# A change to a kernel

A Trainium2 kernel in Tile. Each change is traced through the code before it is run; then its result is given, and at the end why.

## The inputs

From the reference program:

~~~python
kernel_name = 'mk_adj_resnorm_d2_adj_512_0dd8aa'
def setup_inputs(seed: int = 0):
    np.random.seed(seed)
    _w = jnp.asarray
    def _rec_inputs():
        import jax
        import jax.numpy as jnp
        _gk = jax.random.key(seed)
        x = -0.0005207 + 1.001 * jax.random.normal(jax.random.fold_in(_gk, 1), (4096, 512), jnp.float32)
        _a = jax.random.bernoulli(jax.random.fold_in(_gk, 2), 0.00390625, (4096, 4096))
        _a = jnp.logical_or(_a, jnp.swapaxes(_a, -1, -2))
        _a = jnp.logical_or(_a, jnp.eye(4096, dtype=bool))
        _af = _a.astype(jnp.float32)
        adj = _af
        return x, adj
    x, adj = _rec_inputs()
    def _L0_gnn_setup():
        import jax, jax.numpy as jnp
        import numpy as np
        N, F, FH, H = (4096, 512, 64, 8)
        ALPHA = 0.2
        key = jax.random.key(seed)
        ks = jax.random.split(key, 6)
        X = jax.random.normal(ks[0], (N, F), dtype=jnp.float32)
        A = (jax.random.uniform(ks[1], (N, N)) < 0.02).astype(jnp.float32)
        glorot_w = (2.0 / (F + FH)) ** 0.5
        glorot_a = (2.0 / (FH + 1)) ** 0.5
        W = jax.random.normal(ks[2], (H, F, FH), dtype=jnp.float32) * glorot_w
        a_self = jax.random.normal(ks[3], (H, FH), dtype=jnp.float32) * glorot_a
        a_neigh = jax.random.normal(ks[4], (H, FH), dtype=jnp.float32) * glorot_a
        b = jnp.zeros((H, FH), dtype=jnp.float32)
        return {'X': X, 'A': A, 'W': W, 'a_self': a_self, 'a_neigh': a_neigh, 'b': b}
    _L0_gnn_all = _L0_gnn_setup()
    _L0_gnn_in = {k: v for k, v in _L0_gnn_all.items() if k in ('W', 'a_self', 'a_neigh', 'b', )}
    del _L0_gnn_all
    def _L1_gnn_setup():
        import jax, jax.numpy as jnp
        import numpy as np
        N = 4096
        DIM_IN = 512
        DIM_Q = 512
        DIM_K = 512
        N_GRAPHS = 32
        key = jax.random.key(seed)
        ks = jax.random.split(key, 9)
        x = jax.random.normal(ks[0], (N, DIM_IN), dtype=jnp.float32)
        b = jax.random.normal(ks[1], (N, N), dtype=jnp.float32)
        edge_encoding = jax.random.normal(ks[2], (N, N), dtype=jnp.float32)
        ptr = jnp.arange(N_GRAPHS + 1, dtype=jnp.int64) * (N // N_GRAPHS)
        s_in = 1.0 / np.sqrt(DIM_IN)
        Wq = jax.random.normal(ks[3], (DIM_Q, DIM_IN), dtype=jnp.float32) * s_in
        bq = jnp.zeros((DIM_Q,), dtype=jnp.float32)
        Wk = jax.random.normal(ks[4], (DIM_K, DIM_IN), dtype=jnp.float32) * s_in
        bk = jnp.zeros((DIM_K,), dtype=jnp.float32)
        Wv = jax.random.normal(ks[5], (DIM_K, DIM_IN), dtype=jnp.float32) * s_in
        bv = jnp.zeros((DIM_K,), dtype=jnp.float32)
        return {'x': x, 'b': b, 'edge_encoding': edge_encoding, 'ptr': ptr, 'Wq': Wq, 'bq': bq, 'Wk': Wk, 'bk': bk, 'Wv': Wv, 'bv': bv}
    _L1_gnn_all = _L1_gnn_setup()
    _L1_gnn_in = {k: v for k, v in _L1_gnn_all.items() if k in ('ptr', 'Wq', 'bq', 'Wk', 'bk', 'Wv', 'bv', )}
    del _L1_gnn_all
    return {
        "x": x,
        "adj": adj,
        "L0_gnn_W": _L0_gnn_in["W"],
        "L0_gnn_a_self": _L0_gnn_in["a_self"],
        "L0_gnn_a_neigh": _L0_gnn_in["a_neigh"],
        "L0_gnn_b": _L0_gnn_in["b"],
        "L1_gnn_ptr": _L1_gnn_in["ptr"],
        "L1_gnn_Wq": _L1_gnn_in["Wq"],
        "L1_gnn_bq": _L1_gnn_in["bq"],
        "L1_gnn_Wk": _L1_gnn_in["Wk"],
        "L1_gnn_bk": _L1_gnn_in["bk"],
        "L1_gnn_Wv": _L1_gnn_in["Wv"],
        "L1_gnn_bv": _L1_gnn_in["bv"],
    }
~~~

## The kernel

This version passes the check below. Parts that the changes do not touch are left out, as marked.

~~~python
import math
from contextlib import ExitStack
import concourse.bass as bass
import concourse.tile as tile
from concourse import mybir
from concourse.bass import ts
from concourse.masks import make_identity
from concourse._compat import with_exitstack
F32 = mybir.dt.float32
BF16 = mybir.dt.bfloat16
I32 = mybir.dt.int32
AF = mybir.ActivationFunctionType
OP = mybir.AluOpType
AX = mybir.AxisListType
PSUM = bass.MemoryType.PSUM
DRAM = bass.MemoryType.DRAM
P = 128
ALPHA = 0.2
EPS = 1e-5
OFF_MASK = -1000000.0
LOWEST = -3.4e38
def row_bcast(v, n):
    return bass.AP(tensor=v.tensor, offset=v.offset, ap=[[0, P], [1, n]])
# ... lines 24 to 41 left out
):
    nc = tc.nc
    N, F = x.shape
    H, _, FH = W.shape
    NT = N // P
    FC = F // P
    NPTR = ptr.shape[0]
    G = 4
    GF = G * FH
    NG = H // G
    HALF = N // 2
    scale = 1.0 / float(F) ** 0.5
    const = ctx.enter_context(tc.tile_pool(name="const", bufs=1))
    small = ctx.enter_context(tc.tile_pool(name="small", bufs=4))
    dram = ctx.enter_context(tc.tile_pool(name="dram", bufs=1, space=DRAM))
    h_d = dram.tile([N, GF * (NG - 1)], F32, name="h_d")
    x1_d = dram.tile([N, F], F32, name="x1_d")
    qT_d = dram.tile([F, N], F32, name="qT_d")
    ident = const.tile([P, P], F32, name="ident")
    make_identity(nc, ident)
    neg_half = const.tile([P, 1], F32, name="neg_half")
    nc.gpsimd.memset(neg_half, -0.5)
    def layernorm(dst, src):
        stats = small.tile([P, 6], F32, name="stats")
        nc.vector.bn_stats(stats, src)
        mv = small.tile([P, 2], F32, name="mv")
        nc.vector.bn_aggr(mv, stats)
        ve = small.tile([P, 1], F32, name="ve")
        nc.gpsimd.tensor_scalar_add(ve, mv[:, 1:2], EPS)
        rstd = small.tile([P, 1], F32, name="rstd")
        nc.gpsimd.tensor_tensor(rstd, ve, neg_half, OP.pow)
        nc.vector.tensor_scalar(dst, src, mv[:, 0:1], rstd, op0=OP.subtract, op1=OP.mult)
    def evacuate(i, dst, src):
        if i % 4 == 3:
            nc.vector.tensor_copy(dst, src)
        else:
            nc.scalar.copy(dst, src)
    gcol = const.tile([P, NT], F32, name="gcol")
    with tc.tile_pool(name="ids", bufs=1) as ids:
        p_i = ids.tile([P, NPTR], I32, name="p_i")
        nc.sync.dma_start(p_i, row_bcast(ptr, NPTR))
        p_f = ids.tile([P, NPTR], F32, name="p_f")
        nc.vector.tensor_copy(p_f, p_i)
        n_i = ids.tile([P, NT], I32, name="n_i")
        nc.gpsimd.iota(n_i, pattern=[[P, NT]], base=0, channel_multiplier=1)
        n_f = ids.tile([P, NT], F32, name="n_f")
# ... lines 88 to 93 left out
    with tc.tile_pool(name="head", bufs=1) as head, tc.tile_pool(
        name="xin", bufs=2
    ) as xin, tc.tile_pool(name="arow", bufs=3) as arow, tc.tile_pool(
        name="work", bufs=3
    ) as work, tc.tile_pool(name="pt", bufs=3) as ptp, tc.tile_pool(
        name="ps_t", bufs=3, space=PSUM
    ) as ps_t, tc.tile_pool(name="ps_o", bufs=2, space=PSUM) as ps_o:
        for g in range(NG):
            h0 = g * G
            w_sb = head.tile([P, FC, G, FH], F32, name="w_sb")
# ... lines 104 to 108 left out
            for name, v in (("as_b", a_self), ("an_b", a_neigh), ("b_b", b)):
                vecs[name] = head.tile([P, G, FH], F32, name=name)
# ... lines 111 to 114 left out
            feats = head.tile([P, NT, G, FH], F32, name="feats")
            s_col = head.tile([P, NT, G], F32, name="s_col")
            s_col2 = head.tile([P, NT, G], F32, name="s_col2")
            t_row = head.tile([P, G, N], F32, name="t_row")
            for j in range(NT):
                xt = xin.tile([P, F], F32, name="xt")
                nc.sync.dma_start(xt, x[ts(j, P), :])
                pt = ps_t.tile([P, FC, P], F32, name="ps_tr")
                for c in range(FC):
                    nc.tensor.transpose(pt[:, c, :], xt[:, ts(c, P)], ident)
                xT = xin.tile([P, FC, P], F32, name="xT")
                nc.scalar.copy(xT, pt)
                pf = ps_o.tile([P, GF], F32, name="ps_acc")
# ... lines 128 to 136 left out
                prod = xin.tile([P, G, FH], F32, name="prod")
                nc.vector.tensor_mul(prod, feats[:, j], vecs["as_b"])
                nc.vector.tensor_reduce(s_col[:, j, :], prod, AX.X, OP.add)
                prod = xin.tile([P, G, FH], F32, name="prod")
                nc.vector.tensor_mul(prod, feats[:, j], vecs["an_b"])
                t_col = small.tile([P, G], F32, name="t_col")
                nc.vector.tensor_reduce(t_col, prod, AX.X, OP.add)
                pb = ps_t.tile([P, G, P], F32, name="ps_tr")
# ... lines 145 to 150 left out
            for i in range(NT):
                a_half = []
                for q in range(2):
                    a_q = arow.tile([P, HALF], F32, name="a_q")
# ... lines 155 to 157 left out
                if g == NG - 1:
                    xt = xin.tile([P, F], F32, name="xt")
                    nc.sync.dma_start(xt, x[ts(i, P), :])
                    hp = xin.tile([P, GF * (NG - 1)], F32, name="hp")
                    nc.sync.dma_start(hp, h_d[ts(i, P), :])
                sums = small.tile([P, G], F32, name="sums")
                acc = ps_o.tile([P, G, FH], F32, name="ps_acc")
                for h in range(G):
                    d = work.tile([P, N], F32, name="d")
                    mx = small.tile([P, 2], F32, name="mx")
# ... lines 168 to 179 left out
                    nm = small.tile([P, 1], F32, name="nm")
# ... lines 181 to 184 left out
                    for k in range(NT // 8):
                        pt = ps_t.tile([P, 8, P], F32, name="ps_tr")
                        for u in range(8):
                            nc.tensor.transpose(pt[:, u, :], d[:, ts(8 * k + u, P)], ident)
                        pT = ptp.tile([P, 8, P], F32, name="pT")
# ... lines 190 to 199 left out
                rs = small.tile([P, G], F32, name="rs")
                nc.vector.reciprocal(rs, sums)
                o = xin.tile([P, G, FH], F32, name="o")
# ... lines 203 to 217 left out
    keep = ctx.enter_context(tc.tile_pool(name="keep", bufs=1))
    kT = keep.tile([P, FC, N], F32, name="kT")
    v_sb = keep.tile([P, NT, F], F32, name="v_sb")
    grow = keep.tile([P, N], BF16, name="grow")
    with tc.tile_pool(name="wts", bufs=1) as wts, tc.tile_pool(
        name="prep", bufs=3
    ) as prep, tc.tile_pool(name="x1T", bufs=2) as x1Tp, tc.tile_pool(
        name="ps_p", bufs=3, space=PSUM
    ) as ps_p, tc.tile_pool(name="ps_m", bufs=4, space=PSUM) as ps_m:
        wT = {}
        for name, w in (("k", Wk), ("v", Wv), ("q", Wq)):
            wT[name] = wts.tile([P, FC, F], F32, name="wT_" + name)
            for c in range(FC):
                wn = prep.tile([P, F], F32, name="xn")
                nc.sync.dma_start(wn, w[ts(c, P), :])
                pw = ps_p.tile([P, FC, P], F32, name="ps_tr")
# ... lines 234 to 236 left out
        bk_c = wts.tile([P, FC], F32, name="bk_c")
        bq_c = wts.tile([P, FC], F32, name="bq_c")
# ... lines 239 to 241 left out
        bv_b = wts.tile([P, F], F32, name="bv_b")
        nc.sync.dma_start(bv_b, row_bcast(bv, F))
        for k in range(NT // 4):
            pg = ps_p.tile([P, 4, P], F32, name="ps_tr")
# ... lines 246 to 251 left out
        for blk in range(NT // 4):
            x1T = x1Tp.tile([P, FC, 4, P], F32, name="x1T")
            for u in range(4):
                xn = prep.tile([P, F], F32, name="xn")
                nc.sync.dma_start(xn, x1_d[ts(4 * blk + u, P), :])
                px = ps_p.tile([P, FC, P], F32, name="ps_tr")
# ... lines 258 to 260 left out
            for c in range(FC):
                pk = ps_m.tile([P, 4 * P], F32, name="ps_mm")
# ... lines 263 to 273 left out
            for c in range(FC):
                pq = ps_m.tile([P, 4 * P], F32, name="ps_mm")
# ... lines 276 to 283 left out
                qs = prep.tile([P, 4 * P], F32, name="qs")
                nc.vector.tensor_scalar(
                    qs, pq, bq_c[:, c : c + 1], scale, op0=OP.add, op1=OP.mult
                )
                nc.gpsimd.dma_start(qT_d[ts(c, P), ts(blk, 4 * P)], qs)
            for u in range(4):
                pv = ps_m.tile([P, F], F32, name="ps_mm")
# ... lines 291 to 299 left out
    CH = 1024
    NB = 512
    with tc.tile_pool(name="rows", bufs=2) as rows, tc.tile_pool(
        name="score", bufs=2
    ) as score, tc.tile_pool(name="pt1", bufs=2) as ptp, tc.tile_pool(
        name="ps_s", bufs=2, space=PSUM
    ) as ps_s, tc.tile_pool(name="ps_t1", bufs=2, space=PSUM) as ps_t, tc.tile_pool(
        name="ps_o1", bufs=2, space=PSUM
    ) as ps_o:
        for i in range(NT):
            gi = gcol[:, i : i + 1]
            qT = rows.tile([P, FC, P], F32, name="qT")
            nc.sync.dma_start(qT, qT_d[:, ts(i, P)].rearrange("(c p) n -> p c n", p=P))
            x1t = rows.tile([P, F], F32, name="x1t")
            nc.sync.dma_start(x1t, x1_d[ts(i, P), :])
            s = score.tile([P, N], F32, name="s")
            mx = small.tile([P, N // NB], F32, name="mx1")
            a_c = None
            for n in range(N // NB):
                r = (n * NB) % CH
                if r == 0:
                    a_c = rows.tile([P, CH], F32, name="a_c")
                    nc.sync.dma_start(a_c, adj[ts(i, P), n * NB : n * NB + CH])
                pq = ps_s.tile([P, NB], F32, name="ps_qk")
# ... lines 324 to 332 left out
                sn = s[:, ts(n, NB)]
                nc.vector.scalar_tensor_tensor(sn, gn, gi, pq, op0=OP.is_equal, op1=OP.mult)
                w = rows.tile([P, NB], F32, name="w")
                nc.vector.tensor_scalar(
                    w, gn, gi, 2.0 - 2.0 * OFF_MASK, op0=OP.is_equal, op1=OP.mult
                )
                nc.vector.scalar_tensor_tensor(
                    w, w, 2.0 * OFF_MASK, a_c[:, r : r + NB], op0=OP.add, op1=OP.mult
                )
                nc.vector.tensor_tensor_reduce(
                    sn, sn, w, 1.0, LOWEST, OP.add, OP.max, mx[:, n : n + 1]
                )
            nm = small.tile([P, 1], F32, name="nm1")
            nc.vector.tensor_reduce(nm, mx, AX.X, OP.max, negate=True)
            den = small.tile([P, 1], F32, name="den")
            nc.scalar.activation(s, s, AF.Exp, bias=nm, scale=1.0, accum_out=den)
            nc.vector.scalar_tensor_tensor(s, grow, gi, s, op0=OP.is_equal, op1=OP.mult)
            po = ps_o.tile([P, F], F32, name="ps_pv")
            for k in range(NT // 8):
                pt = ps_t.tile([P, 8, P], F32, name="ps_tr")
                for u in range(8):
                    nc.tensor.transpose(pt[:, u, :], s[:, ts(8 * k + u, P)], ident)
                pT = ptp.tile([P, 8, P], F32, name="pT1")
# ... lines 356 to 361 left out
            rd = small.tile([P, 1], F32, name="rd")
            nc.vector.reciprocal(rd, den)
            y = rows.tile([P, F], F32, name="y")
            nc.vector.scalar_tensor_tensor(y, po, rd, x1t, op0=OP.mult, op1=OP.add)
            layernorm(y, y)
            nc.gpsimd.dma_start(out[ts(i, P), :], y)
F32R = mybir.dt.float32r
def broadcast_rows(v, parts, n):
    return bass.AP(tensor=v.tensor, offset=v.offset, ap=[[0, parts], [1, n]])
@with_exitstack
def adjacency_streamed_path(
    ctx: ExitStack,
    tc: tile.TileContext,
    flag: bass.AP,
# ... lines 376 to 389 left out
):
    nc = tc.nc
    N, F = x.shape
    H, _, FH = W.shape
    NT = N // P
    FC = F // P
    PR = H // 2
    FP = 2 * FH
    BIG = 2.0**60
    C = 1024
    CT = C // P
    NCH = N // C
    HB = C // 2
    CK = 1024
    NPTR = ptr.shape[0]
    scale = 1.0 / float(F) ** 0.5
    S_MAX = 30.0
    P_MAX = math.exp((1.0 - ALPHA) * S_MAX)
    ctx.enter_context(tc.manual_schedule(engines={mybir.EngineType.PE}))
    const = ctx.enter_context(tc.tile_pool(name="fconst", bufs=1))
    first_pass = ExitStack()
    early = first_pass.enter_context(tc.tile_pool(name="early", bufs=1, side="right"))
    small = ctx.enter_context(tc.tile_pool(name="fsmall", bufs=3))
    dram = ctx.enter_context(tc.tile_pool(name="fdram", bufs=1, space=DRAM))
    g_d = dram.tile([PR, NT // 4, P, 4 * FP], F32, name="g_d")
    f_d = dram.tile([PR, NT // 4, P, 4 * 2 * FP], F32, name="f_d")
    pu_d = dram.tile([2 * H, N], F32, name="pu_d")
    at_d = dram.tile([NCH, NT, P, C], F32, name="at_d")
    hs_d = dram.tile([N, FP * (PR - 1)], F32, name="hs_d")
    ident = const.tile([P, P], F32, name="ident_f")
    make_identity(nc, ident)
    NE = 6 * H
    comb = const.tile([P, 2, 2 * H + 1], F32, name="comb")
    for q in range(2):
        for k in range(2):
            lo = 64 * q + 3 * H * k
            nc.vector.tensor_reduce(
                comb[:, q, k * H : (k + 1) * H],
                ident[:, lo : lo + 3 * H].rearrange("p (i h) -> p h i", i=3),
                AX.X,
                OP.add,
            )
        nc.vector.tensor_copy(comb[:, q, 2 * H :], ident[:, 64 * q + NE : 64 * q + NE + 1])
    nc.vector.tensor_scalar_mul(comb[:, :, :H], comb[:, :, :H], 2.0)
    nc.vector.tensor_scalar_mul(comb[:, :, H : 2 * H], comb[:, :, H : 2 * H], -1.0)
    neg_half = const.tile([P, 1], F32, name="neg_half_f")
    nc.gpsimd.memset(neg_half, -0.5)
    neg_half_4 = const.tile([P, 4], F32, name="neg_half_4")
    nc.gpsimd.memset(neg_half_4, -0.5)
    neg_quarter = const.tile([P, 1], F32, name="neg_quarter")
    nc.gpsimd.memset(neg_quarter, -0.25)
    ones_col = const.tile([P, 1], F32, name="ones_col")
    nc.gpsimd.memset(ones_col, 1.0)
    ident_b = const.tile([P, P], BF16, name="ident_b")
    nc.vector.tensor_copy(ident_b, ident)
    stack = const.tile([P, 2 * H], F32, name="stack")
    nc.vector.tensor_reduce(
        stack,
        ident.rearrange("p (c k) -> p k c", c=FC)[:, : 2 * H, :],
        AX.X,
        OP.add,
    )
    d_all = const.tile([P, NT, H], F32, name="d_all")
    pu_all = const.tile([P, NT, 2, H], F32, name="pu_all")
    p_all, u_all = pu_all[:, :, 0, :], pu_all[:, :, 1, :]
    n0 = const.tile([P, NT], F32, name="n0")
    nb_all = const.tile([P, NT, H], F32, name="nb_all")
    e_all = early.tile([P, NT, 2, H], F32, name="e_all")
    e_b = const.tile([P, NT, H, 6], BF16, name="e_b")
    e_p = early.tile([P, NT, 64], BF16, name="e_p")
    nc.vector.memset(e_p, 0.0)
    nc.vector.memset(e_p[:, :, NE : NE + 1], 1.0)
    z_all = const.tile([P, NT, H], F32, name="z_all")
    binp = const.tile([P, N * N // (P * CK)], F32, name="binp")
    S_col = const.tile([P, PR], F32, name="S_col")
    def layernorm_coefficients(srcs):
        n = len(srcs)
        stats = small.tile([P, n, 6], F32, name="stats_f")
        mv = small.tile([P, n, 2], F32, name="mv_f")
        for u, src in enumerate(srcs):
            nc.vector.bn_stats(stats[:, u, :], src)
            nc.vector.bn_aggr(mv[:, u, :], stats[:, u, :])
        rstd = small.tile([P, n], F32, name="rstd_f")
        nc.gpsimd.tensor_scalar_add(rstd, mv[:, :, 1], EPS)
        nc.gpsimd.tensor_tensor(rstd, rstd, neg_half_4[:, :n], OP.pow)
        nmr = small.tile([P, n], F32, name="nmr_f")
        nc.gpsimd.tensor_tensor(nmr, mv[:, :, 0], rstd, OP.mult)
        nc.gpsimd.tensor_scalar_mul(nmr, nmr, -1.0)
        return rstd, nmr
    gfp = ctx.enter_context(tc.tile_pool(name="gs", bufs=2))
    fsp = ctx.enter_context(tc.tile_pool(name="fs", bufs=2))
    atp = ctx.enter_context(tc.tile_pool(name="at", bufs=6))
    qp = ctx.enter_context(tc.tile_pool(name="q", bufs=6))
    sgp = ctx.enter_context(tc.tile_pool(name="marks", bufs=9))
    rowp = ctx.enter_context(tc.tile_pool(name="rows_f", bufs=2))
    urowp = ctx.enter_context(tc.tile_pool(name="urows", bufs=1))
    evp = ctx.enter_context(tc.tile_pool(name="ev", bufs=1))
    hp_ = ctx.enter_context(tc.tile_pool(name="hout", bufs=1))
    ckp = ctx.enter_context(tc.tile_pool(name="ck", bufs=2))
    ps0 = ctx.enter_context(tc.tile_pool(name="ps_misc", bufs=1, space=PSUM))
    banks = [ps0]
    def misc(shape, dtype=F32):
        banks.append(banks.pop(0))
        return banks[-1].tile(shape, dtype, name="ps_m")
# ... lines 494 to 496 left out
    pools["adj"] = first_pass.enter_context(tc.tile_pool(name="adjp", bufs=2, side="right"))
    def load_adjacency(c, j):
        a_b = pools["adj"].tile([P, CT, 4 * P], BF16, name="a_bf")
        a_bs[c, j] = a_b
        return nc.gpsimd.dma_start(
            a_b, adj[ts(c, C), j * P : (j + 4) * P].rearrange("(t p) n -> p t n", p=P)
        )
    with tc.tile_pool(name="setup1", bufs=1, side="right") as one, tc.tile_pool(
        name="setup2", bufs=2, side="right"
    ) as two, tc.tile_pool(name="setup3", bufs=3, side="right") as three, tc.tile_pool(
        name="xtp", bufs=4, side="right"
    ) as xtp, tc.tile_pool(name="ps_setup", bufs=7, space=PSUM) as pss:
        NB = NT // 4
        xts, xTs, sts = {}, {}, {}
        def load_rows(k):
            xts[k] = []
            for u in range(4):
                xt = xtp.tile([P, F], F32, name="xt_f")
                nc.sync.dma_start(xt, x[ts(4 * k + u, P), :])
                xts[k].append(xt)
        load_rows(0)
        w_sb = one.tile([P, FC, H * FH], F32, name="w_sb_f")
# ... lines 519 to 523 left out
        a_b2 = two.tile([P, PR, 2, FP], F32R, name="fst").bitcast(F32)
# ... lines 525 to 531 left out
        b_row = one.tile([P, H * FH], F32, name="b_row")
        nc.sync.dma_start(b_row, broadcast_rows(b, P, H * FH))
        b_col = one.tile([P, PR], F32, name="b_col")
# ... lines 535 to 538 left out
        wa = one.tile([P, FC, 32], F32, name="wa")
        nc.vector.memset(wa, 0.0)
        for c in range(FC):
            for k in range(2):
                prod = three.tile([P, H, FH], F32, name="fb")
                nc.vector.tensor_mul(
                    prod, w_sb[:, c].rearrange("p (h o) -> p h o", h=H), a_b2[:, k]
                )
                nc.vector.tensor_reduce(wa[:, c, k * H : (k + 1) * H], prod, AX.X, OP.add)
        xs = one.tile([P, FC, NB], F32, name="xs")
        def turn_rows(k):
            xT = xTs[k] = two.tile([P, FC, 4, P], F32, name="xT_f")
            for c in range(FC):
                pt = pss.tile([P, 4, P], F32, name="ps_set")
                for u in range(4):
                    nc.tensor.transpose(pt[:, u, :], xts[k][u][:, ts(c, P)], ident)
                nc.scalar.activation(
                    xT[:, c], pt, AF.Identity, accum_out=xs[:, c, k : k + 1]
                )
        def scores(k):
            ps = pss.tile([P, 4 * P], F32, name="ps_set")
            for c in range(FC):
                nc.tensor.matmul(
                    ps[32 * c : 32 * c + 32, :],
                    wa[:, c, :],
                    xTs[k][:, c].rearrange("p u n -> p (u n)"),
                    start=True,
                    stop=True,
                )
            st = sts[k] = one.tile([P, 4 * P], F32, name="st")
            nc.scalar.copy(st, ps)
        def exponentials(k):
            blk = slice(4 * k, 4 * k + 4)
            pts = pss.tile([P, 4, 2, H], F32, name="ps_set")
            for u in range(4):
                nc.tensor.matmul(
                    pts[:, u].rearrange("p k h -> p (k h)"),
                    sts[k][:, ts(u, P)],
                    stack,
                    start=(u == 0),
                    stop=True,
                    skip_group_check=True,
                )
            s_c, t_c = pts[:, :, 0, :], pts[:, :, 1, :]
            nc.scalar.activation(e_all[:, blk, 1, :], t_c, AF.Exp)
            nc.scalar.activation(e_all[:, blk, 0, :], t_c, AF.Exp, scale=ALPHA)
            nc.scalar.activation(d_all[:, blk, :], t_c, AF.Exp, scale=ALPHA - 1.0)
            nc.scalar.activation(u_all[:, blk, :], s_c, AF.Exp, scale=-ALPHA)
            nc.scalar.activation(p_all[:, blk, :], s_c, AF.Exp, scale=1.0 - ALPHA)
            nc.vector.tensor_scalar_mul(nb_all[:, blk, :], d_all[:, blk, :], -BIG)
            eb = e_b[:, blk]
            for i in range(2):
                src = e_all[:, blk, i, :]
                rest = small.tile([P, 4, H], F32, name="rest")
                nc.vector.tensor_copy(eb[:, :, :, 3 * i], src)
                nc.vector.tensor_sub(rest, src, eb[:, :, :, 3 * i])
                nc.vector.tensor_copy(eb[:, :, :, 3 * i + 1], rest)
                nc.vector.tensor_sub(eb[:, :, :, 3 * i + 2], rest, eb[:, :, :, 3 * i + 1])
            ep = e_p[:, :, :NE].rearrange("p j (m h) -> p j h m", h=H)
            nc.vector.tensor_copy(ep[:, blk], eb)
            for i, v in ((0, -2.0), (1, 2.0)):
                part = e_b[:, blk, :, 3 * i : 3 * i + 3]
                nc.vector.tensor_scalar_mul(part, part, v)
            j = 4 * k + 3
            nc.vector.tensor_scalar_mul(e_b[:, j, 1::2, :], e_b[:, j, 1::2, :], 0.5)
            for i, v in ((0, 0.5), (1, 0.0)):
                half = ep[:, j, 1::2, 3 * i : 3 * i + 3]
                nc.vector.tensor_scalar_mul(half, half, v)
        def rows_of_exponentials(k):
            pr = pss.tile([2 * H, 4, P], F32, name="ps_set")
            for u in range(4):
                nc.tensor.transpose(
                    pr[:, u, :], pu_all[:, 4 * k + u].rearrange("p k h -> p (k h)"), ident
                )
            row = one.tile([2 * H, 4 * P], F32, name="pu_row")
            nc.scalar.copy(row, pr.rearrange("p u n -> p (u n)"))
            nc.gpsimd.dma_start(pu_d[:, ts(k, 4 * P)], row)
        def features(k, u):
            pf = pss.tile([P, H * FH], F32, name="ps_set")
            for c in range(FC):
                nc.tensor.matmul(
                    pf, xTs[k][:, c, u, :], w_sb[:, c, :], start=(c == 0), stop=(c == FC - 1)
                )
            fb = three.tile([P, H, FH], F32, name="fb")
            nc.vector.tensor_add(fb.rearrange("p h o -> p (h o)"), pf, b_row)
            return fb
        def scaled_features(k, u, fb):
            j = 4 * k + u
            gst = two.tile([P, PR, 2, FH], F32, name="gst")
            nc.vector.tensor_tensor(
                gst.rearrange("p r h o -> p (r h) o"),
                fb,
                e_all[:, j, 1, :, None].to_broadcast([P, H, FH]),
                OP.mult,
            )
            fst = two.tile([P, PR, 2, FP], F32R, name="fst")
            fr = fb.rearrange("p (r h) o -> p r (h o)", h=2)
            nc.scalar.activation(fst[:, :, 0, :], fr, AF.Copy, scale=-1.0)
            nc.vector.scalar_tensor_tensor(
                fst[:, :, 1, :],
                fr,
                -1.0,
                fst[:, :, 0, :].bitcast(F32),
                op0=OP.mult,
                op1=OP.subtract,
            )
            for dst, n, src in (
                (g_d, FP, gst.rearrange("p r h o -> p r (h o)")),
                (f_d, 2 * FP, fst.rearrange("p r s n -> p r (s n)").bitcast(F32)),
            ):
                nc.gpsimd.dma_start(dst[:, k, :, ts(u, n)].rearrange("r p n -> p r n"), src)
        turn_rows(0)
        for k in range(NB):
# ... lines 652 to 670 left out
            rows_of_exponentials(k)
            if k + 1 < NB:
                exponentials(k + 1)
            if k in (4, 5):
                tc.keep_in_program_order(load_adjacency(0, 4 * (k - 4)))
        xsum = one.tile([P, FC], F32, name="xsum")
        nc.vector.tensor_reduce(xsum, xs, AX.X, OP.add)
        pS = pss.tile([P, PR], F32, name="ps_set")
        for r in range(PR):
# ... lines 680 to 687 left out
        nc.vector.scalar_tensor_tensor(
            S_col, b_col, float(N), pS, op0=OP.mult, op1=OP.add
        )
    psa = ctx.enter_context(tc.tile_pool(name="ps_acc_f", bufs=1, space=PSUM))
    dens = psa.tile([P, HB], F32, name="dens")
    nc.vector.memset(dens, 0.0)
    okp = const.tile([P, 1], F32, name="okp")
    tot = const.tile([1, 2], F32, name="tot")
    def kind_of_scores(lp):
        ok = lp.tile([P, 5], F32, name="ok")
        ext = lp.tile([P, 5], F32, name="ext")
        for i, (v, op) in enumerate(
            ((p_all, OP.max), (d_all, OP.max), (p_all, OP.min), (d_all, OP.min))
        ):
            rows = lp.tile([P, NT], F32, name="rows")
            nc.vector.tensor_reduce(rows, v, AX.X, op)
            nc.vector.tensor_reduce(ext[:, i : i + 1], rows, AX.X, op)
        nc.vector.tensor_reduce(ext[:, 4:5], n0, AX.X, OP.min)
        nc.vector.tensor_scalar(ok[:, 0:2], ext[:, 0:2], P_MAX, None, op0=OP.is_le)
        nc.vector.tensor_scalar(ok[:, 2:4], ext[:, 2:4], 1.0 / P_MAX, None, op0=OP.is_ge)
        nc.vector.tensor_scalar(ok[:, 4:5], ext[:, 4:5], N / 2.0, None, op0=OP.is_ge)
        nc.vector.tensor_reduce(okp, ok, AX.X, OP.add)
    def kind_of_graphs(lp):
        p_i = lp.tile([NPTR, 1], I32, name="p_if")
        nc.sync.dma_start(p_i, ptr[:, None])
        p_f = lp.tile([NPTR, 1], F32, name="p_ff")
        nc.vector.tensor_copy(p_f, p_i)
        n_i = lp.tile([NPTR, 2, NT], I32, name="n_if")
        nc.gpsimd.iota(n_i, pattern=[[P - 1, 2], [P, NT]], base=0, channel_multiplier=0)
        n_f = lp.tile([NPTR, 2, NT], F32, name="n_ff")
        nc.vector.tensor_copy(n_f, n_i)
        nc.vector.tensor_scalar(n_f, n_f, p_f, None, op0=OP.is_ge)
        yield 0.0
        pg = misc([1, 2 * NT])
# ... lines 722 to 724 left out
        gid = lp.tile([1, 2, NT], F32, name="gid")
        nc.vector.tensor_copy(gid.rearrange("p a b -> p (a b)"), pg)
        same = lp.tile([1, NT], F32, name="same")
        nc.vector.tensor_tensor(same, gid[:, 0, :], gid[:, 1, :], OP.is_equal)
        new = lp.tile([1, NT], F32, name="new")
        nc.vector.memset(new, 1.0)
        nc.vector.tensor_tensor(new[:, 1:], gid[:, 0, 1:], gid[:, 1, : NT - 1], OP.not_equal)
        nc.vector.tensor_mul(same, same, new)
        nc.vector.tensor_reduce(tot[:, 0:1], same, AX.X, OP.add)
        yield 0.3
    def kind_of_inputs(lp):
        bad = lp.tile([P, 2], F32, name="bad")
        nc.vector.tensor_reduce(bad[:, 0:1], binp, AX.X, OP.add)
        nc.vector.tensor_scalar(bad[:, 1:2], bad[:, 0:1], 0.0, None, op0=OP.is_le)
        nc.vector.tensor_add(okp, okp, bad[:, 1:2])
        yield 0.0
        pk = misc([1, 1])
        nc.tensor.matmul(pk, okp, ones_col, start=True, stop=True)
        nc.vector.tensor_add(tot[:, 1:2], tot[:, 0:1], pk)
        nc.vector.tensor_scalar(tot[:, 0:1], tot[:, 1:2], 6.0 * P + NT - 0.5, None, op0=OP.is_lt)
        nc.vector.tensor_copy(flag, tot[:, 0:1])
        yield 0.3
    L1 = {}
    def weights_of_layer_1(keep, wp):
        L1["M"] = keep.tile([P, FC, F], F32, name="M_sb")
        L1["wvT"] = keep.tile([P, FC, F], F32, name="wvT")
        L1["zb"] = keep.tile([P, FC], F32, name="zb")
        L1["ub"] = keep.tile([P, F], F32, name="ub")
        L1["cb"] = keep.tile([P, 1], F32, name="cb")
        L1["bv"] = keep.tile([P, F], F32, name="bv_row")
        nc.sync.dma_start(L1["bv"], broadcast_rows(bv, P, F))
        cols = {}
        for name, v in (("q", bq), ("k", bk)):
            cols[name] = wp.tile([P, FC], F32, name="b_" + name)
# ... lines 759 to 763 left out
        for name, w in (("q", Wq), ("k", Wk), ("v", Wv)):
            ws[name] = wp.tile([P, FC, F], F32, name="w_" + name)
# ... lines 766 to 768 left out
        for m in range(FC):
            pm = misc([P, F])
            for o in range(FC):
# ... lines 772 to 777 left out
                )
            nc.scalar.mul(L1["M"][:, m, :], pm, scale)
            yield 3.7
        for o in range(FC):
# ... lines 782 to 788 left out
        for m in range(FC):
            for o in range(FC):
# ... lines 791 to 796 left out
                )
        nc.scalar.mul(L1["zb"], pz, scale)
        yield 2.0
        pu = misc([P, F])
        pc = misc([P, 1])
        kb = wp.tile([P, FC, P], F32, name="kb")
        nc.vector.tensor_copy(kb, cols["k"][:, :, None].to_broadcast([P, FC, P]))
        for dst, rhs in ((pu, ws["q"]), (pc, cols["q"][:, :, None])):
            for o in range(FC):
                nc.tensor.matmul(
                    dst, kb[:, o, :], rhs[:, o, :], start=(o == 0), stop=(o == FC - 1)
                )
        nc.scalar.mul(L1["ub"], pu, scale)
        nc.scalar.mul(L1["cb"], pc, scale)
        yield 4.5
    def layer_1(blk, x1b, lp, lp1, lp2):
        x1T = lp2.tile([P, FC, 4 * P], F32, name="x1T")
# ... lines 814 to 818 left out
        a4 = lp1.tile([P, 4, P], F32, name="a4")
# ... lines 820 to 827 left out
        off = small.tile([P, 4], F32, name="off")
        rr = small.tile([P, 4], F32, name="rr")
        yield 2.5
        zT = lp1.tile([P, FC, 4 * P], F32, name="zT")
        for c in range(FC):
            pz = misc([P, 4 * P])
            for f in range(FC):
# ... lines 835 to 840 left out
                )
            nc.scalar.activation(zT[:, c, :], pz, AF.Identity, bias=L1["zb"][:, c : c + 1])
            if c == 1:
                for u in range(4):
                    nc.scalar.activation(
                        a4[:, u, :], a4[:, u, :], AF.Copy, scale=2.0, accum_out=off[:, u : u + 1]
                    )
                    xu = lp1.tile([P, F], F32, name="xu")
                    nc.vector.tensor_tensor_reduce(
                        xu, x1b[:, u, :], L1["ub"], 1.0, 0.0, OP.mult, OP.add, rr[:, u : u + 1]
                    )
                nc.gpsimd.tensor_scalar(off, off, 0.5, -float(P), op0=OP.mult, op1=OP.add)
                nc.gpsimd.tensor_add(off, off, n0[:, 4 * blk : 4 * blk + 4])
                nc.gpsimd.tensor_scalar(rr, rr, L1["cb"], None, op0=OP.add)
            if c % 2:
                yield 7.2
        pq = misc([P, 4, P])
        ns = lp1.tile([P, 4, P], F32, name="ns")
        nm = small.tile([P, 4], F32, name="nm_f")
        for u in range(4):
            for f in range(FC):
                nc.tensor.matmul(
                    pq[:, u, :],
                    zT[:, f, ts(u, P)],
                    x1T[:, f, ts(u, P)],
                    start=(u == 0 and f == 0),
                    stop=(f == FC - 1),
                    skip_group_check=True,
                )
        for u in range(4):
            nc.vector.tensor_tensor_reduce(
# ... lines 872 to 875 left out
                -LOWEST,
                OP.add,
                OP.min,
                nm[:, u : u + 1],
            )
        nc.gpsimd.tensor_sub(nm, nm, rr)
        nc.gpsimd.tensor_scalar(nm, nm, 0.0, None, op0=OP.min)
        eb = small.tile([P, 4], F32, name="eb")
        nc.gpsimd.tensor_add(eb, nm, rr)
        den = small.tile([P, 4], F32, name="den_f")
        for u in range(4):
            nc.scalar.activation(
                ns[:, u, :],
                ns[:, u, :],
                AF.Exp,
                bias=eb[:, u : u + 1],
                scale=-1.0,
                accum_out=den[:, u : u + 1],
            )
        e0 = small.tile([P, 4], F32, name="e0")
        nc.scalar.activation(e0, nm, AF.Exp)
        nc.gpsimd.tensor_tensor(e0, e0, off, OP.mult)
        nc.gpsimd.tensor_add(e0, e0, den)
        rd = small.tile([P, 4], F32, name="rd_f")
# ... lines 900 to 902 left out
        def values(u):
            pv = misc([P, F])
            for f in range(FC):
                nc.tensor.matmul(
                    pv,
                    x1T[:, f, ts(u, P)],
                    L1["wvT"][:, f, :],
                    start=(f == 0),
                    stop=(f == FC - 1),
                )
            vs[u] = lp.tile([P, F], F32, name="v_t")
            nc.vector.tensor_add(vs[u], pv, L1["bv"])
        def rows_out(us):
            ys = []
            for u in us:
                po = misc([P, F])
                nc.tensor.matmul(po, pT[:, u, :], vs[u], start=True, stop=True)
                y = lp.tile([P, F], F32, name="y_f")
                nc.vector.scalar_tensor_tensor(
                    y, po, rd[:, u : u + 1], x1b[:, u, :], op0=OP.mult, op1=OP.add
                )
                ys.append(y)
            rstd, nmr = layernorm_coefficients(ys)
            for i, u in enumerate(us):
                nc.scalar.activation(
                    ys[i], ys[i], AF.Identity, bias=nmr[:, i : i + 1], scale=rstd[:, i : i + 1]
                )
                nc.gpsimd.dma_start(out[ts(4 * blk + u, P), :], ys[i])
# ... lines 931 to 936 left out
        pT = lp1.tile([P, 4, P], F32, name="pT_f")
# ... lines 938 to 945 left out
        yield 1.9
    checked = []
    def bring(r, c, j):
        at = atp.tile([P, C], F32R, name="at")
        ats[r, c, j] = at
        if r:
            nc.sync.dma_start(at.bitcast(F32), at_d[c, j])
            return
        if j % 4 == 0 and (c, j) not in a_bs:
            load_adjacency(c, j)
        a_b = a_bs[c, j - j % 4]
# ... lines 957 to 961 left out
    def load_block():
        k = len(checked)
        per = N // CK
        if k < per * NT:
            ck = ckp.tile([P, CK], F32, name="ck")
            nc.sync.dma_start(ck, adj[ts(k // per, P), ts(k % per, CK)])
            checked.append(ck)
    def check_block(k):
        ck = checked[k]
        tc.keep_in_program_order(nc.scalar.activation(ck, ck, AF.Square, bias=neg_half))
        nc.scalar.activation(
            ck, ck, AF.Abs, bias=neg_quarter, accum_out=binp[:, k : k + 1]
        )
    def rows_of_layer_0(blk, hst, lp):
        x1b = lp.tile([P, 4, F], F32, name="x1b")
        for u in range(4):
            it = 4 * blk + u
            nc.sync.dma_start(x1b[:, u, :], x[ts(it, P), :])
            hp = lp.tile([P, F - FP], F32, name="hp_l")
            nc.sync.dma_start(hp, hs_d[ts(it, P), :])
            for dst, src in (
                (x1b[:, u, : F - FP], hp),
                (x1b[:, u, F - FP :], hst[:, it % CT, :]),
            ):
                nc.vector.scalar_tensor_tensor(dst, src, 0.0, dst, op0=OP.max, op1=OP.add)
        rstd, nmr = layernorm_coefficients([x1b[:, u, :] for u in range(4)])
        for u in range(4):
            nc.scalar.activation(
                x1b[:, u, :],
                x1b[:, u, :],
                AF.Identity,
                bias=nmr[:, u : u + 1],
                scale=rstd[:, u : u + 1],
            )
        return x1b
    def sums_to_rows(r, c, acc, accf, ae, u_row):
        its = slice(c * CT, (c + 1) * CT)
        pair = slice(2 * r, 2 * r + 2)
        y = evp.tile([P, C], F32, name="ys")
        nc.vector.scalar_tensor_tensor(
# ... lines 1002 to 1004 left out
            u_row,
            op0=OP.add,
            op1=OP.mult,
        )
        nc.vector.tensor_add(y, y, acc.rearrange("p s n -> p (s n)"))
        dcs = evp.tile([P, HB], F32, name="dcs")
        nc.scalar.copy(dcs, dens)
        if r == 0:
            aes = qp.tile([P, C], F32, name="q")[:, :HB]
            nc.scalar.copy(aes, ae)
        def pieces():
            if r == 0:
# ... lines 1017 to 1026 left out
                nc.vector.tensor_scalar(
                    n0[:, its], pz[:, :, 2 * H], -1.0, float(N), op0=OP.mult, op1=OP.add
                )
                z = z_all[:, its, :]
                nc.vector.tensor_tensor(z, pz[:, :, H : 2 * H], p_all[:, its, :], OP.mult)
                nc.vector.tensor_tensor(z, pz[:, :, :H], z, OP.add)
                zt = small.tile([P, CT, H], F32, name="zt")
                nc.vector.tensor_tensor(
                    zt, u_all[:, its, :], n0[:, its, None].to_broadcast([P, CT, H]), OP.mult
                )
                nc.vector.tensor_add(z, z, zt)
# ... lines 1038 to 1041 left out
            parts = small.tile([P, 2, 4, 2, 2], F32, name="parts")
            for s in range(2):
                nc.vector.tensor_reduce(
# ... lines 1045 to 1047 left out
                    .rearrange("p t h (k i) -> p t h k i", k=2),
                    AX.X,
                    OP.add,
                )
            parts = parts.rearrange("p s t h k -> p (s t) h k")
            rd = small.tile([P, CT, 2], F32, name="rd2")
            nc.vector.tensor_tensor(rd, parts[:, :, :, 1], p_all[:, its, pair], OP.mult)
            nc.vector.tensor_tensor(rd, parts[:, :, :, 0], rd, OP.add)
            nc.vector.tensor_tensor(rd, rd, z_all[:, its, pair], OP.add)
            nc.vector.reciprocal(rd, rd)
            if r == 0:
                yield 0.6
            hst = hp_.tile([P, CT, FP], F32, name="hst")
            for t4 in range(0, CT, 4):
# ... lines 1062 to 1064 left out
                nc.vector.tensor_tensor(
                    hst[:, t4 : t4 + 4, :].rearrange("p t (h o) -> p t h o", h=2),
                    fin.rearrange("p t (h o) -> p t h o", h=2),
                    rd[:, t4 : t4 + 4, :, None].to_broadcast([P, 4, 2, FH]),
                    OP.mult,
                )
                if t4 == 0:
# ... lines 1072 to 1075 left out
            if r < PR - 1:
                nc.gpsimd.dma_start(
                    hs_d[ts(c, C), ts(r, FP)].rearrange("(t p) n -> p t n", p=P), hst
                )
            else:
                work.append(two_blocks(c, first, hst))
            yield 1.8
        return pieces()
    def two_blocks(c, first, hst):
        lp = pools["lp"]
        args = (lp, pools["lp1"], pools["lp2"])
        one = layer_1(2 * c, first, *args)
        for _ in range(3):
            yield next(one)
        other = layer_1(2 * c + 1, rows_of_layer_0(2 * c + 1, hst, lp), *args)
        for piece in (other, one, other, one, one, other, one, one, other, one):
            yield next(piece)
        yield from other
# ... lines 1094 to 1096 left out
    def run_pieces(budget):
        state["credit"] += budget
        while state["credit"] > 0.0 and (work or ends):
            queue = ends if ends and (state["worked"] or not work) else work
            state["worked"] = queue is work
            try:
                state["credit"] -= next(queue[0])
            except StopIteration:
                queue.pop(0)
        if not (work or ends):
            state["credit"] = 0.0
    steps = [(r, c, j) for r in range(PR) for c in range(NCH) for j in range(NT)]
    def main_pass(r, budgets, ae=None):
        for c in range(NCH):
            p_row = []
            for h in range(2):
                p_row.append(rowp.tile([P, C], F32, name=f"p_row{h}"))
                nc.sync.dma_start(p_row[h], broadcast_rows(pu_d[2 * r + h, ts(c, C)], P, C))
            u_row = urowp.tile([P, C], F32, name="u_row")
# ... lines 1116 to 1120 left out
            acc = psa.tile([P, 2, HB], F32, name="acc")
            accf = psa.tile([P, 2, HB], F32, name="accf")
            for j0 in range(0, NT, 4):
                at_step = steps.index((r, c, j0))
                four = range(j0, j0 + 4)
                f_s = fsp.tile([P, 4, 2, FP], F32R, name="f_s")
# ... lines 1127 to 1129 left out
                g_s = gfp.tile([P, 4, 2, FH], F32, name="g_s")
# ... lines 1131 to 1136 left out
                for j in four:
                    for h in range(2):
                        hh = 2 * r + h
                        q = qs[j, h] = qp.tile([P, C], F32, name="q")
                        d_j = d_all[:, j, hh : hh + 1]
                        nc.vector.scalar_tensor_tensor(
                            q, p_row[h], d_j, ats[r, c, j].bitcast(F32), op0=OP.max, op1=OP.mult
                        )
                        mark = marks[j, h] = sgp.tile([P, C], BF16, name="mark")
                        if j % 4 == 3 and h == 1:
                            nc.vector.tensor_scalar(mark, q, d_j, None, op0=OP.is_gt)
                        else:
                            nc.scalar.activation(
                                mark, q, AF.Sigmoid, bias=nb_all[:, j, hh : hh + 1], scale=BIG
                            )
                for j in four:
                    for w in range(2):
                        for s in range(2):
                            nc.tensor.matmul(
                                accf[:, s, :],
                                f_s[:, j % 4, w, :],
                                ats[r, c, j][:, ts(s, HB)],
                                start=(j == 0 and w == 0),
                                stop=(j == NT - 1 and w == 1),
                            )
                if r == 0:
# ... lines 1163 to 1185 left out
                for j in four:
                    for s in range(2):
                        for h in range(2):
                            lo = 32 * (2 * s + h)
                            nc.tensor.matmul(
                                dens[lo : lo + 6, :],
                                e_b[:, j, 2 * r + h, :],
                                marks[j, h][:, ts(s, HB)],
                                start=(j == 0),
# ... lines 1195 to 1198 left out
                if r:
                    group = (at_step - NT * NCH) // 4
                    if group == 0:
                        load_block()
                        load_block()
                    for _ in range(1 + (group % 3 == 2)):
# ... lines 1205 to 1209 left out
    with tc.tile_pool(name="ps_ae", bufs=1, space=PSUM) as psx:
        ae = psx.tile([P, HB], F32, name="ae")
# ... lines 1212 to 1217 left out
    banks.extend([ctx.enter_context(tc.tile_pool(name="ps_misc2", bufs=2, space=PSUM))] * 2)
    for x_ in steps[NT * NCH : NT * NCH + 4]:
        bring(*x_)
    with tc.tile_pool(name="keep_f", bufs=1) as keep:
        with tc.tile_pool(name="wl1", bufs=1, side="right") as wp:
# ... lines 1223 to 1228 left out
        with tc.tile_pool(name="lp", bufs=2) as lp, tc.tile_pool(
            name="lp1", bufs=1
        ) as lp1, tc.tile_pool(name="lp2", bufs=2) as lp2:
# ... lines 1232 to 1236 left out
def tile_gat_then_graph_attention(ctx: ExitStack, tc: tile.TileContext, *args: bass.AP):
    nc = tc.nc
    keep = ctx.enter_context(tc.tile_pool(name="flag", bufs=1))
    flag = keep.tile([1, 1], I32, name="flag")
    adjacency_streamed_path(tc, flag, *args)
    other = nc.values_load(flag[0:1, 0:1], min_val=0, max_val=1)
    with tc.If(other > 0):
        general_path(tc, *args)
_INS = [
# ... lines 1246 to 1259 left out
_OUTS = [((4096, 512), "float32")]
def kernel(**inputs):
# ... lines 1262 to 1268 left out
    for name in _INS:
        a = _np.ascontiguousarray(inputs[name])
        arrays[f"in_{name}_dram"] = a
        args.append(nc.dram_tensor(f"in_{name}_dram", a.shape, _mybir.dt.from_np(a.dtype), kind="ExternalInput").ap())
    for i, (shape, dtype) in enumerate(_OUTS):
        dt = _mybir.dt.from_np(_np.dtype(dtype))
        args.append(nc.dram_tensor(f"out_{i}_dram", shape, dt, kind="ExternalOutput").ap())
# ... lines 1276 to 1281 left out
~~~

## The check

Each version is built for the chip and then run in the instruction-level simulator with its race detector on. The run must end, and the outputs must be finite and agree with the reference within bounds. A version can fail by a data race, a semaphore race, a deadlock, NaN or inf, wrong values, a read of memory that it has not written, or a refusal by the build. The simulator fills memory that was never written with NaN and refuses most reads of bytes that still belong to an earlier tile. Tile gives a tile its slot at its first write; tiles of one tag take their slots in the order in which the code first writes them, while other ready work may be reordered; a deadlock over slots is found when the kernel is built.

## Change 1, to the kernel above

~~~diff
--- before.py
+++ after.py
@@ -400,7 +400,7 @@
     CT = C // P
     NCH = N // C
     HB = C // 2
-    CK = 1024
+    CK = 512
     NPTR = ptr.shape[0]
     scale = 1.0 / float(F) ** 0.5
     S_MAX = 30.0
@@ -436,8 +436,6 @@
     nc.gpsimd.memset(neg_half, -0.5)
     neg_half_4 = const.tile([P, 4], F32, name="neg_half_4")
     nc.gpsimd.memset(neg_half_4, -0.5)
-    neg_quarter = const.tile([P, 1], F32, name="neg_quarter")
-    nc.gpsimd.memset(neg_quarter, -0.25)
     ones_col = const.tile([P, 1], F32, name="ones_col")
     nc.gpsimd.memset(ones_col, 1.0)
     ident_b = const.tile([P, P], BF16, name="ident_b")
@@ -460,7 +458,8 @@
     nc.vector.memset(e_p, 0.0)
     nc.vector.memset(e_p[:, :, NE : NE + 1], 1.0)
     z_all = const.tile([P, NT, H], F32, name="z_all")
-    binp = const.tile([P, N * N // (P * CK)], F32, name="binp")
+    held = const.tile([P, CK], BF16, name="held")
+    nc.gpsimd.memset(held, 1.0)
     S_col = const.tile([P, PR], F32, name="S_col")
     def layernorm_coefficients(srcs):
         n = len(srcs)
@@ -485,6 +484,7 @@
     urowp = ctx.enter_context(tc.tile_pool(name="urows", bufs=1))
     evp = ctx.enter_context(tc.tile_pool(name="ev", bufs=1))
     hp_ = ctx.enter_context(tc.tile_pool(name="hout", bufs=1))
+    kindp = ctx.enter_context(tc.tile_pool(name="kinds", bufs=1))
     ckp = ctx.enter_context(tc.tile_pool(name="ck", bufs=2))
     ps0 = ctx.enter_context(tc.tile_pool(name="ps_misc", bufs=1, space=PSUM))
     banks = [ps0]
@@ -599,18 +599,13 @@
             for i, v in ((0, -2.0), (1, 2.0)):
                 part = e_b[:, blk, :, 3 * i : 3 * i + 3]
                 nc.vector.tensor_scalar_mul(part, part, v)
-            j = 4 * k + 3
-            nc.vector.tensor_scalar_mul(e_b[:, j, 1::2, :], e_b[:, j, 1::2, :], 0.5)
-            for i, v in ((0, 0.5), (1, 0.0)):
-                half = ep[:, j, 1::2, 3 * i : 3 * i + 3]
-                nc.vector.tensor_scalar_mul(half, half, v)
         def rows_of_exponentials(k):
             pr = pss.tile([2 * H, 4, P], F32, name="ps_set")
             for u in range(4):
                 nc.tensor.transpose(
                     pr[:, u, :], pu_all[:, 4 * k + u].rearrange("p k h -> p (k h)"), ident
                 )
-            row = one.tile([2 * H, 4 * P], F32, name="pu_row")
+            row = one.tile([P, 4 * P], F32, name="st")[: 2 * H]
             nc.scalar.copy(row, pr.rearrange("p u n -> p (u n)"))
             nc.gpsimd.dma_start(pu_d[:, ts(k, 4 * P)], row)
         def features(k, u):
@@ -668,9 +663,9 @@
                 scores(k + 1)
             fbs.append(features(k, 3))
             scaled_features(k, 3, fbs[3])
-            rows_of_exponentials(k)
             if k + 1 < NB:
                 exponentials(k + 1)
+            rows_of_exponentials(k)
             if k in (4, 5):
                 tc.keep_in_program_order(load_adjacency(0, 4 * (k - 4)))
         xsum = one.tile([P, FC], F32, name="xsum")
@@ -734,8 +729,8 @@
         yield 0.3
     def kind_of_inputs(lp):
         bad = lp.tile([P, 2], F32, name="bad")
-        nc.vector.tensor_reduce(bad[:, 0:1], binp, AX.X, OP.add)
-        nc.vector.tensor_scalar(bad[:, 1:2], bad[:, 0:1], 0.0, None, op0=OP.is_le)
+        nc.vector.tensor_reduce(bad[:, 0:1], held, AX.X, OP.min)
+        nc.vector.tensor_scalar(bad[:, 1:2], bad[:, 0:1], 0.5, None, op0=OP.is_ge)
         nc.vector.tensor_add(okp, okp, bad[:, 1:2])
         yield 0.0
         pk = misc([1, 1])
@@ -967,11 +962,12 @@
             nc.sync.dma_start(ck, adj[ts(k // per, P), ts(k % per, CK)])
             checked.append(ck)
     def check_block(k):
-        ck = checked[k]
-        tc.keep_in_program_order(nc.scalar.activation(ck, ck, AF.Square, bias=neg_half))
-        nc.scalar.activation(
-            ck, ck, AF.Abs, bias=neg_quarter, accum_out=binp[:, k : k + 1]
-        )
+        is_0 = kindp.tile([P, CK], BF16, name="is_0")
+        nc.gpsimd.tensor_scalar(is_0, checked[k], 0.0, None, op0=OP.is_equal)
+        is_1 = kindp.tile([P, CK], BF16, name="is_1")
+        nc.gpsimd.tensor_scalar(is_1, checked[k], 1.0, None, op0=OP.is_equal)
+        nc.gpsimd.tensor_add(is_0, is_0, is_1)
+        nc.gpsimd.tensor_tensor(held, held, is_0, OP.mult)
     def rows_of_layer_0(blk, hst, lp):
         x1b = lp.tile([P, 4, F], F32, name="x1b")
         for u in range(4):
@@ -1143,12 +1139,9 @@
                             q, p_row[h], d_j, ats[r, c, j].bitcast(F32), op0=OP.max, op1=OP.mult
                         )
                         mark = marks[j, h] = sgp.tile([P, C], BF16, name="mark")
-                        if j % 4 == 3 and h == 1:
-                            nc.vector.tensor_scalar(mark, q, d_j, None, op0=OP.is_gt)
-                        else:
-                            nc.scalar.activation(
-                                mark, q, AF.Sigmoid, bias=nb_all[:, j, hh : hh + 1], scale=BIG
-                            )
+                        nc.scalar.activation(
+                            mark, q, AF.Sigmoid, bias=nb_all[:, j, hh : hh + 1], scale=BIG
+                        )
                 for j in four:
                     for w in range(2):
                         for s in range(2):
@@ -1201,7 +1194,7 @@
                     if group == 0:
                         load_block()
                         load_block()
-                    for _ in range(1 + (group % 3 == 2)):
+                    for _ in range(3 - (group % 3 == 2)):
                         check_block(done[0])
                         done[0] += 1
                         load_block()
~~~

### Trace

1. The hunks in order.
   - `CK` goes from 1024 to 512, which sets the `ck` tile width and the block indices.
   - `neg_quarter` is removed.
   - `binp` is replaced by `held` [P,512] BF16, set to 1.0 on GpSimd.
   - A new pool `kindp`, bufs=1, opens before `ckp`.
   - In `exponentials`, the halvings of `e_b` and `ep` at `j = 4 * k + 3` are removed.
   - `pu_row` is replaced by the first 16 partitions of a tile under tag `st` in pool `one`.
   - `rows_of_exponentials(k)` moves behind `exponentials(k + 1)`.
   - `kind_of_inputs` takes a min over `held`.
   - `check_block` becomes four GpSimd instructions.
   - The VectorE `is_gt` branch for marks is removed.
   - The checks per group become `3 - (group % 3 == 2)`.

2. Coverage with the new `CK`. `per = N // CK` is 8 and `per * NT` is 256. Groups with r≥1 number 3·4·8 = 96, from `group = (at_step - NT * NCH) // 4`, which gives 0 at step 128 and 95 at step 508. Groups with remainder 2 number 32, so the checks are 96·3 − 32 = 256. Block 0 reads `adj` rows 0–127, columns 0–511; block 100 has 100//8 = 12 and 100%8 = 4, so columns 2048–2559; block 255 has row block 31 and columns 3584–4095. The old count was 96 + 32 = 128 blocks of 1024. Every element is covered once, and `checked[255]` exists.

3. Can the `ck` slots jam? With bufs=2, group 0 loads blocks 0 and 1, checks 0, loads 2, checks 1, loads 3, checks 2, loads 4. Load k+2 needs the slot of block k, whose last readers are the two `tensor_scalar` reads in `check_block(k)`, earlier in the code. At the end, `if k < per * NT` stops the loads after 255. No load waits on a later check.

4. Can `is_0` and `is_1` jam or be read unwritten? Each has its own tag with one slot. For block k, `is_0` is written, then `is_1`, then `is_0 + is_1`, then `held * is_0`. The last reader of `is_1` is the add, and the last of `is_0` is the mult; block k+1 writes only after those. `checked[k]` is written by `nc.sync.dma_start` before. The memset writes all of `held`. The Trainium skill's GPSIMD page warns that consecutive Pool instructions do not synchronise the cores when one reads partitions another core wrote; here every operand keeps its partition, and Tile tracks the same-tile dependency. That removes the ordering question.

5. Legality of the new operands. All GpSimd operands are in SBUF, so the PSUM ban is not touched. `is_equal` goes from F32 to BF16 with values 0 and 1, exact. The printed code already uses GpSimd `tensor_scalar` with an immediate and `None`, although with other ops; the Trainium skill does not name `is_equal` on GpSimd either way, so a small doubt remains. The reduce takes BF16 to the F32 column `bad[:, 0:1]`, with min, so nothing accumulates in low precision.

6. The flag. An element 0 gives 1+0, an element 1 gives 0+1, any other gives 0. `held` stays 1 only if all were binary; the min is 1.0 and `is_ge 0.5` gives 1. `okp` is then 5 + 1 = 6 per partition, and `tot` is 768 plus up to 32 for `same`; the threshold 6·128 + 32 − 0.5 is unchanged. A nonbinary element still selects the general path. The call sites of `kind_of_inputs` are not printed, but the calls to `check_block` sit where they did, so the read follows the same set of writes.

7. Are the marks and weights still in agreement? `q = max(p, d) * a`. For a=0 the sigmoid argument is −BIG·d, giving 0; for a=1 and p≤d, q equals d and the argument is 0, giving 0.5; for p>d, it gives 1. So a sigmoid mark is (a + a[p>d])/2, while `is_gt` gave a[p>d]. With weights −2·e0 and 2·e1 the sums are −e0·a − e0·a[p>d] and e1·a + e1·a[p>d]. `comb` adds 2·e0·a and −e1·a from `e_p`, leaving e0·a[p≤d] and e1·a[p>d]. Under `is_gt` the weights were ∓e, with `e_p` at 0.5 and 0, for the same result. The halvings touched j%4==3 and odd heads (`1::2`), precisely the branch `j % 4 == 3 and h == 1`, since hh = 2r+1. Both halves of the convention leave together. 0.5 is exact in BF16.

8. Who else could use the old weights? `accf` uses `f_s` and `ats`; printed uses of `marks` are only `dens`. Lines 1163–1185 are left out, so the use of `e_p` there is not visible; its output feeds `pz`, as step 7 assumes. `ep` and `eb` remain defined where used, and removed `j` has no later reader in that function.

9. The shared tag `st`. Would a row tile take the slot while `sts[k+1]` is still needed? Code order of first writes is st0, st1 (k=0), row0, st2, row1, …, st7, row6, row7. In trip 0, `scores(1)` writes st1, `exponentials(1)` reads it in four matmuls, and only then `rows_of_exponentials(0)` writes row0. Had the call not moved, row0 would have waited for a reader on PE issued after its own transposes; the move puts reader before taker. In trip 3, st4 is read before row3. In trip 7 there is no `exponentials(8)`, and row7 follows row6, freed by its DMA to `pu_d`. Then `scores(k+2)` waits for the row DMA, which needs only PE work already passed.

10. PE is manually ordered, so test PSUM against it. `pts` of k+1 takes a `ps_set` slot before `pr` of k, and its readers need nothing from `pr`. The copy out of `pr` waits for matmuls ahead of the transposes on PE. No cycle forms. `exponentials(k+1)` writes `pu_all` columns 4k+4 to 4k+7; `pr` reads 4k to 4k+3, disjoint and written earlier. The slice `[: 2 * H]` has 16 rows from partition 0, matching `pr` and `pu_d[:, ts(k, 512)]`.

11. Space. `ck` falls by 4096 bytes, `binp` by 512, `pu_row` by 2048; `held` adds 1024 and `kindp` 2048. The persistent total shrinks. `neg_quarter` has no printed reader left; the ACT ordering hint left with the instruction it ordered.

12. Weighing. No fault emerged. The riskiest access is the `st` slot taken by row k, closed by `exponentials(k + 1)` standing ahead of `rows_of_exponentials(k)`. The residual doubt is `is_equal` on GpSimd at build time and the unprinted lines. A pass is forecast.

Verdict before the run: it passes the check (chance of passing: 83 in 100).

### Result

The version passed the check. It also gave the right result on a Trainium2 chip.

## Why change 1 passed

A near version was refused by the build:

~~~text
AssertionError: tensor_scalar on nc.gpsimd: op0=add and op1=abs_max must each be one of bypass, add, subtract, mult, max, min, is_equal, is_gt, is_ge, is_le, is_lt, the Pool engine's TENSOR_SCALAR op set (neuron-cc: NCC_IXCG966 "Instruction engine check failed (Pool)"; a bit-vector op pair is a Vector-engine-only form there, NCC_IBIR766). not_equal and the bit-vector ops run on nc.vector.tensor_scalar; divide, pow, mod and abs_max on neither engine's tensor_scalar
  line 1233, in tile_gat_then_graph_attention: adjacency_streamed_path(tc, flag, *args)
  line 1218, in adjacency_streamed_path: main_pass(1, [3.0] * NCH)
  line 1197, in main_pass: check_block(done[0])
[cut]
~~~

From that version to this one:

~~~diff
--- before.py
+++ after.py
@@ -485,4 +485,5 @@
     evp = ctx.enter_context(tc.tile_pool(name="ev", bufs=1))
     hp_ = ctx.enter_context(tc.tile_pool(name="hout", bufs=1))
+    kindp = ctx.enter_context(tc.tile_pool(name="kinds", bufs=1))
     ckp = ctx.enter_context(tc.tile_pool(name="ck", bufs=2))
     ps0 = ctx.enter_context(tc.tile_pool(name="ps_misc", bufs=1, space=PSUM))
@@ -962,10 +963,10 @@
             checked.append(ck)
     def check_block(k):
-        nc.gpsimd.tensor_scalar(
-            checked[k], checked[k], -0.5, 0.0, op0=OP.add, op1=OP.abs_max
-        )
-        half = ckp.tile([P, CK], BF16, name="half")
-        nc.gpsimd.tensor_scalar(half, checked[k], 0.5, None, op0=OP.is_equal)
-        nc.gpsimd.tensor_tensor(held, held, half, OP.mult)
+        is_0 = kindp.tile([P, CK], BF16, name="is_0")
+        nc.gpsimd.tensor_scalar(is_0, checked[k], 0.0, None, op0=OP.is_equal)
+        is_1 = kindp.tile([P, CK], BF16, name="is_1")
+        nc.gpsimd.tensor_scalar(is_1, checked[k], 1.0, None, op0=OP.is_equal)
+        nc.gpsimd.tensor_add(is_0, is_0, is_1)
+        nc.gpsimd.tensor_tensor(held, held, is_0, OP.mult)
     def rows_of_layer_0(blk, hst, lp):
         x1b = lp.tile([P, 4, F], F32, name="x1b")
~~~

The place most likely to break is the new `check_block`, which moves the binary test from ScalarE (`AF.Square`, `AF.Abs`) to GpSimd. The near version did the move with three instructions, the first a `tensor_scalar` with `op0=OP.add, op1=OP.abs_max`, and the build refused that one. The message names the pair: both ops of a GpSimd `tensor_scalar` must come from a short list, and `abs_max` is not on it; `abs_max` runs on neither engine's `tensor_scalar`. The rule comes from the message.

This version writes `op0=OP.is_equal` against 0.0 and against 1.0, each with `None` as second scalar, and `is_equal` is on the list. The sum `is_0 + is_1` is 1 for a binary element and 0 otherwise, so on a 0/1 adjacency `held` and its min carry the same verdict as `binp` did.

The rest holds from the code. Checks number 96·3 − 32 = 256, the blocks of 128 by 512. Every mark is now a sigmoid, and the halvings that served `is_gt` leave with it. `exponentials(k + 1)` reads its `st` tile before `rows_of_exponentials(k)` takes the tag's only slot. The same version gave the right result on a chip. How far the near version would have got past the refusal is not run.

The trace in hindsight. Step 5 met the deciding line, the `is_equal` on GpSimd, but left it as "a small doubt"; the message settles it, since `is_equal` is in the listed set. Steps 2, 7 and 9 closed the block count, the mark weights and the `st` slot. The recount agrees: 256 checks, 768 plus up to 32 in `tot`, 4096, 512 and 2048 bytes freed against 1024 and 2048 added. Step 8 rested on left-out lines for `e_p`, step 6 on unprinted calls of `kind_of_inputs`.

To carry over. When a check moves to GpSimd `tensor_scalar`, compare both `op0` and `op1` with the op set that the build message lists: `is_equal` is in it, `abs_max` is not.
